# A change to a kernel

A Trainium2 kernel in Tile for eight cores. Each change is traced through the code before it is run; then its result is given, and at the end why.

## The inputs

From the reference program:

~~~python
kernel_name = 'mk_prb_d1_jaxref_r8_58dbd1'
~~~

The reference program's inputs, by name, type and shape, before any split over the cores:

~~~text
L0_attn_x: bfloat16 [16, 512, 128]
L0_attn_ln_g: bfloat16 [128]
L0_attn_ln_b: bfloat16 [128]
L0_attn_Wq: bfloat16 [128, 128]
L0_attn_bq: bfloat16 [128]
L0_attn_Wk: bfloat16 [128, 128]
L0_attn_bk: bfloat16 [128]
L0_attn_Wv: bfloat16 [128, 128]
L0_attn_bv: bfloat16 [128]
L0_ffn_router_w: bfloat16 [8, 128]
L0_ffn_expert_bias: bfloat16 [8]
L0_ffn_w1: bfloat16 [8, 256, 128]
L0_ffn_w3: bfloat16 [8, 256, 128]
L0_ffn_w2: bfloat16 [8, 128, 256]
L0_ffn_sw1: bfloat16 [2, 256, 128]
L0_ffn_sw3: bfloat16 [2, 256, 128]
L0_ffn_sw2: bfloat16 [2, 128, 256]
~~~

## The kernel

This version passes the check below.

~~~python
import ml_dtypes
import numpy as np
from concourse import mybir
import concourse.bass as bass
F32 = mybir.dt.float32
BF = mybir.dt.bfloat16
I32 = mybir.dt.int32
U32 = mybir.dt.uint32
AF = mybir.ActivationFunctionType
ALU = mybir.AluOpType
AX = mybir.AxisListType
EPS = 1e-5
SHIFT = 60.0
SAFE_BOUND = 132.0
NT = 23
def input_shard_spec():
    return {"L0_attn_x": (("core_a", "core_b", "hbm"), None, None)}
def _consts():
    p = np.arange(128)
    ident = np.eye(128)
    blockones = (p[:, None] // 8 == np.arange(16)[None, :]).astype(np.float64)
    sel = np.zeros((128, 64))
    for j in range(4):
        for c in range(9):
            sel[32 * j + c, 16 * j + c] = 1.0
    before = (p[:, None] < p[None, :]).astype(np.float64)
    bfc = np.concatenate([ident, blockones, sel, before], axis=1).astype(ml_dtypes.bfloat16)
    mk = (p[:, None] % 32 // 8 == np.arange(4)[None, :]).astype(np.float32)
    h = np.arange(16)
    spare_row = 32 * (h // 4) + 8 * ((h % 4 + 1) % 4)
    place = np.zeros((128, 4, 128))
    spare = np.zeros((128, 4))
    for i in h:
        place[i, i % 4, spare_row[i]] = 1.0
        spare[spare_row[i], i % 4] = 1.0
    bfc = np.concatenate([bfc, place.reshape(128, 512).astype(ml_dtypes.bfloat16)], axis=1)
    iota = np.tile(np.arange(8, dtype=np.float32)[None, :], (128, 1))
    e = np.arange(8)
    before8 = np.tile((e[None, :] < e[:, None]).astype(np.float32).reshape(1, 64), (128, 1))
    iota24 = np.tile(np.arange(24, dtype=np.float32)[None, :], (128, 1))
    fc = np.concatenate(
        [mk, iota, np.eye(128), spare, 1.0 - spare, before8, iota24], axis=1
    ).astype(np.float32)
    return bfc, fc
def kernel(tc, ins, outs):
    nc = tc.nc
    out = outs[0]
    x = ins["L0_attn_x"]
    bfc_np, fc_np = _consts()
    bfc_d = nc.inline_tensor(bfc_np, name="bf_consts")
    fc_d = nc.inline_tensor(fc_np, name="f_consts")
    xs_d = nc.dram_tensor("xs_dram", [128 * NT, 128], BF)
    y_d = nc.dram_tensor("y_dram", [128 * NT, 128], F32)
    with tc.sbuf_pool(name="sb", bufs=1) as sb, tc.sbuf_pool(name="work", bufs=2) as wk, tc.sbuf_pool(
        name="pp", bufs=16
    ) as pp, tc.psum_pool(name="psS", bufs=3) as psS, tc.psum_pool(name="psB", bufs=1) as psB:
        x_sb = sb.tile([128, 2, 4, 128], BF, name="x_sb")
        for b in range(2):
            nc.sync.dma_start(out=x_sb[:, b], in_=x[b].rearrange("(p j) d -> p j d", p=128))
        bfc = sb.tile([128, 848], BF, name="bfc")
        nc.scalar.dma_start(out=bfc[:, 0:208], in_=bfc_d[:, 0:208])
        fc = sb.tile([128, 236], F32, name="fc")
        ident, blk, sel = bfc[:, 0:128], bfc[:, 128:144], bfc[:, 144:208]
        before = bfc[:, 208:336]
        before8, iota24 = fc[:, 148:212], fc[:, 212:236]
        place = bfc[:, 336:848].rearrange("p (g m) -> p g m", g=4)
        spare, kept = fc[:, 140:144], fc[:, 144:148]
        kmask, iota8, identf = fc[:, 0:4], fc[:, 4:12], fc[:, 12:140]
        w1s = sb.tile([128, 4, 128], BF, name="w1s")
        w3s = sb.tile([128, 4, 128], BF, name="w3s")
        w2s = sb.tile([128, 2, 2, 128], BF, name="w2s")
        wcat = sb.tile([128, 3, 16, 128], BF, name="wcat")
        gg = sb.tile([128, 6, 2, 512], BF, name="gg")
        w2r = gg[:, 0:2].rearrange("p g a t -> p (g a t)").rearrange("p (a e d) -> p a e d", a=2, d=128)
        wt = sb.tile([128, 6, 4, 3, 2, 128], BF, name="wt")
        wts = [wt[:, g] for g in range(6)]
        xrT = sb.tile([128, 2, 512], BF, name="xrT")
        wqkv = sb.tile([128, 3, 128], BF, name="wqkv")
        def tload(dst, src):
            nc.sync.dma_start(out=dst, in_=src, transpose=True)
        tload(w1s[:].rearrange("p t h -> p (t h)"), ins["L0_ffn_sw1"].rearrange("e h d -> (e h) d"))
        for i, n in enumerate(("L0_attn_Wq", "L0_attn_Wk", "L0_attn_Wv")):
            nc.sync.dma_start(out=wqkv[:, i], in_=ins[n][:, :])
        tload(xrT[:].rearrange("p b t -> p (b t)"), x.rearrange("b t d -> (b t) d"))
        nc.sync.dma_start(out=fc[:], in_=fc_d[:, :])
        nc.sync.dma_start(out=bfc[:, 208:336], in_=bfc_d[:, 208:336])
        def late_loads():
            tload(wcat[:, 0].rearrange("p t h -> p (t h)"), ins["L0_ffn_w1"].rearrange("e h d -> (e h) d"))
            tload(wcat[:, 1].rearrange("p t h -> p (t h)"), ins["L0_ffn_w3"].rearrange("e h d -> (e h) d"))
            tload(w2r.rearrange("p a e d -> p a (e d)"), ins["L0_ffn_w2"].rearrange("e d h -> (e d) h"))
            for a in range(2):
                nc.sync.dma_start(out=wcat[:, 2].rearrange("p (e a) d -> p a e d", a=2)[:, a], in_=w2r[:, a])
            nc.sync.dma_start(out=bfc[:, 336:848], in_=bfc_d[:, 336:848])
        def small_loads():
            tload(w3s[:].rearrange("p t h -> p (t h)"), ins["L0_ffn_sw3"].rearrange("e h d -> (e h) d"))
            tload(w2s[:].rearrange("p a e d -> p a (e d)"), ins["L0_ffn_sw2"].rearrange("e d h -> (e d) h"))
        vecs = sb.tile([128, 3], BF, name="vecs")
        for i, n in enumerate(("L0_attn_ln_g", "L0_attn_ln_b", "L0_attn_bq")):
            nc.gpsimd.dma_start(out=vecs[:, i : i + 1], in_=ins[n][:].rearrange("(p o) -> p o", o=1))
        bv = sb.tile([128, 128], BF, name="bv")
        nc.gpsimd.dma_start(
            out=bv[:], in_=ins["L0_attn_bv"][:].rearrange("(o p) -> o p", o=1).to_broadcast([128, 128])
        )
        rw_n = sb.tile([8, 128], BF, name="rw_n")
        nc.gpsimd.dma_start(out=rw_n[:], in_=ins["L0_ffn_router_w"][:, :])
        eb = sb.tile([128, 8], BF, name="eb")
        nc.gpsimd.dma_start(
            out=eb[:], in_=ins["L0_ffn_expert_bias"][:].rearrange("(o p) -> o p", o=1).to_broadcast([128, 8])
        )
        epsc = sb.tile([128, 1], F32, name="epsc")
        nc.vector.memset(epsc[:, 0:1], EPS)
        onesb = sb.tile([128, 128], BF, name="onesb")
        nc.vector.memset(onesb[:], 1.0)
        kg = sb.tile([128, 4, 2, 512], BF, name="kg")
        vp = sb.tile([128, 2, 4, 16, 32], BF, name="vp")
        def clear_v(b, eng):
            eng.memset(vp[:, b].rearrange("p k h c -> p (k h c)").bitcast(F32), 0.0)
            eng.memset(vp[:, b, :, :, 8:9], 1.0)
        clear_v(0, nc.vector)
        warm = sb.tile([128, 2], F32, name="warm")
        nc.scalar.activation(warm[:, 0:1], epsc[:, 0:1], AF.Sqrt)
        bc = lambda ap, sh: ap.to_broadcast(sh)
        mv = sb.tile([128, 2, 4, 2], F32, name="mv")
        rs = sb.tile([128, 2, 2, 4], F32, name="rs")
        xn = sb.tile([128, 2, 4, 128], BF, name="xn")
        xb = sb.tile([128, 2, 4, 128], BF, name="xb")
        xnT = sb.tile([128, 2, 512], BF, name="xnT")
        xaT = sb.tile([128, 2, 512], BF, name="xaT")
        sts = sb.tile([128, 2, 4, 6], F32, name="sts")
        def stat(b, j):
            nc.vector.bn_stats(sts[:, b, j], x_sb[:, b, j])
        def aggr(b, j):
            nc.vector.bn_aggr(mv[:, b, j], sts[:, b, j])
        ve = sb.tile([128, 2, 2, 4], F32, name="ve")
        mhalf = sb.tile([128, 8], F32, name="mhalf")
        nc.vector.memset(mhalf[:], -0.5)
        def var_eps(b, kind):
            if kind:
                nc.vector.tensor_scalar(ve[:, b, 1], mv[:, b, :, 1], 1.0 + EPS, EPS * EPS, ALU.mult, ALU.add)
            else:
                nc.vector.tensor_scalar(ve[:, b, 0], mv[:, b, :, 1], EPS, None, ALU.add)
        def rstd_pow(out_, in_):
            nc.gpsimd.tensor_tensor(out_, in_, mhalf[:, 0 : in_.shape[1]], ALU.pow)
        nmr = sb.tile([128, 3, 4], F32, name="nmr")
        def norm_rows(b, kind, js=range(4)):
            dst = (xn, xb)[kind]
            for j in js:
                rstd = rs[:, b, kind, j : j + 1]
                if b == 0 and kind:
                    nc.vector.tensor_scalar(
                        dst[:, b, j], x_sb[:, b, j], mv[:, b, j, 0:1], rstd, ALU.subtract, ALU.mult
                    )
                else:
                    nc.gpsimd.tensor_scalar(
                        dst[:, b, j], x_sb[:, b, j], rstd, nmr[:, kind if b else 2, j : j + 1], ALU.mult, ALU.add
                    )
        tps = {}
        def norm_t(b, kind, tag):
            tp = tps[b, kind] = bank(tag, BF, "tp")
            for j in range(4):
                nc.tensor.transpose(tp[:, j * 128 : j * 128 + 128], (xn, xb)[kind][:, b, j], ident)
        def norm_evac(b, kind):
            if kind == 0:
                nc.vector.tensor_copy(xnT[:, b], tps[b, 0][:])
            else:
                nc.vector.tensor_scalar(xaT[:, b], tps[b, 1][:], vecs[:, 0:1], vecs[:, 1:2], ALU.mult, ALU.add)
        def bank(tag, dtype=F32, name="bk"):
            return (psS if tag == "S" else psB).tile([128, 512], dtype, name=name, tag=tag)
        ggs = sb.tile([128, 2, 4, 512], BF, name="ggs")
        def shared_h1(b, pair):
            hp = psS.tile([128, 2, 512], F32, name="hp", tag="S")
            u = 2 * pair
            for i in range(2):
                nc.tensor.matmul(hp[:, i], lhsT=w1s[:, u + i], rhs=xnT[:, b], start=True, stop=True)
            nc.scalar.activation(ggs[:, b, u : u + 2], hp[:], AF.Silu)
        def shared_h3(b, u, tag):
            h3 = bank(tag, name="h3")
            nc.tensor.matmul(h3[:], lhsT=w3s[:, u], rhs=xnT[:, b], start=True, stop=True)
            nc.vector.tensor_tensor(ggs[:, b, u], h3[:], ggs[:, b, u], ALU.mult)
        base = sb.tile([128, 2, 4, 128], F32, name="base")
        def shared_w2(b, tag, qts=range(4)):
            fp = bank(tag, name="fp")
            for qt in qts:
                for u in range(4):
                    nc.tensor.matmul(
                        fp[:, qt * 128 : qt * 128 + 128],
                        lhsT=ggs[:, b, u, qt * 128 : qt * 128 + 128],
                        rhs=w2s[:, u % 2, u // 2],
                        start=(u == 0),
                        stop=(u == 3),
                    )
            bv_ = base[:, b, qts.start : qts.stop].rearrange("p q d -> p (q d)")
            xv = (base if b else x_sb)[:, b, qts.start : qts.stop].rearrange("p q d -> p (q d)")
            nc.vector.tensor_tensor(bv_, fp[:, 128 * qts.start : 128 * qts.stop], xv, ALU.add)
        s_u = sb.tile([128, 2, 8], U32, name="s_u")
        wch = sb.tile([128, 2, 8], F32, name="wch")
        ek = sb.tile([1, 24], I32, name="ek")
        xgT = sb.tile([128, 6, 4, 128], BF, name="xgT")
        ysb = sb.tile([128, 2, 512], F32, name="ysb")
        yg = wcat[:, 0:2].rearrange("p m u d -> p (m u d)").bitcast(F32).rearrange("p (t c d) -> p t c d", t=8, c=2)
        def tiles(g):
            return range(4 * g, min(4 * g + 4, NT))
        def blank():
            nc.sync.dma_start(
                out=xs_d[:, :].rearrange("(p a) d -> p (a d)", p=128),
                in_=vp[:].rearrange("p b k h c -> p (b k h c)")[:, 0 : 128 * NT],
            )
        sent = []
        def dispatch(t):
            for c in range(2):
                i = nc.gpsimd.indirect_dma_start(
                    out=xs_d[:, :],
                    out_offset=bass.IndirectOffsetOnAxis(ap=s_u[:, c, t : t + 1], axis=0),
                    in_=xn[:, t // 4, t % 4],
                    in_offset=None,
                )
                for o in sent:
                    tc.declare_no_dep(i.ins, o.ins, reason="every (token, choice) has a slot of its own")
                sent.append(i)
        def fetch(ks, engine=mybir.EngineType.SP):
            queue = nc.sync if engine == mybir.EngineType.SP else nc.gpsimd
            for k in ks:
                v = nc.values_load(
                    ek[0:1, k : k + 1],
                    engines=[engine],
                    min_val=0,
                    max_val=14,
                    skip_runtime_bounds_check_because="clamped to 7 and doubled when computed",
                )
                queue.dma_start(out=wt[:, k // 4, k % 4], in_=wcat[:, :, bass.ds(v, 2)])
        def turn(g0, g1):
            a0, a1 = 4 * g0, min(4 * g1, NT)
            nc.sync.dma_start(
                out=xgT[:, g0:g1].rearrange("p g a s -> p (g a s)")[:, 0 : 128 * (a1 - a0)],
                in_=xs_d[128 * a0 : 128 * a1, :],
                transpose=True,
            )
        def routed_h1(g):
            hp = psS.tile([128, 2, 512], F32, name="hp", tag="S")
            w = 128 * len(tiles(g))
            for h in range(2):
                for i, k in enumerate(tiles(g)):
                    nc.tensor.matmul(
                        hp[:, h, 128 * i : 128 * i + 128],
                        lhsT=wts[g][:, i, 0, h],
                        rhs=xgT[:, g, i],
                        start=True,
                        stop=True,
                    )
            nc.scalar.activation(gg[:, g, :, 0:w], hp[:, :, 0:w], AF.Silu)
        def routed_h3(g, h, tag):
            h3 = bank(tag, name="h3")
            w = 128 * len(tiles(g))
            for i, k in enumerate(tiles(g)):
                nc.tensor.matmul(
                    h3[:, 128 * i : 128 * i + 128], lhsT=wts[g][:, i, 1, h], rhs=xgT[:, g, i], start=True, stop=True
                )
            nc.vector.tensor_tensor(gg[:, g, h, 0:w], h3[:, 0:w], gg[:, g, h, 0:w], ALU.mult)
        def routed_w2(g, tag):
            yp = bank(tag, name="y")
            n = len(tiles(g))
            for i, k in enumerate(tiles(g)):
                for h in range(2):
                    nc.tensor.matmul(
                        yp[:, 128 * i : 128 * i + 128],
                        lhsT=gg[:, g, h, 128 * i : 128 * i + 128],
                        rhs=wts[g][:, i, 2, h],
                        start=(h == 0),
                        stop=(h == 1),
                    )
            ys = ysb[:, g % 2]
            nc.vector.tensor_copy(ys[:, 0 : 128 * n], yp[:, 0 : 128 * n])
            nc.sync.dma_start(
                out=y_d[512 * g : 512 * g + 128 * n, :].rearrange("(a p) d -> p a d", p=128),
                in_=ys[:, 0 : 128 * n].rearrange("p (a d) -> p a d", d=128),
            )
        def collect(t):
            for c in range(2):
                nc.gpsimd.indirect_dma_start(
                    out=yg[:, t, c],
                    out_offset=None,
                    in_=y_d[:, :],
                    in_offset=bass.IndirectOffsetOnAxis(ap=s_u[:, c, t : t + 1], axis=0),
                )
        def combine(t):
            for c in range(2):
                bt = base[:, t // 4, t % 4]
                prev = x_sb[:, 1, t % 4] if t >= 4 and c == 0 else bt
                nc.vector.scalar_tensor_tensor(bt, yg[:, t, c], wch[:, c, t : t + 1], prev, ALU.mult, ALU.add)
        qT = sb.tile([128, 2, 512], BF, name="qT")
        qx = sb.tile([128, 3, 2, 512], BF, name="qx")
        kT = sb.tile([128, 2, 512], BF, name="kT")
        kc = sb.tile([128, 2, 512], BF, name="kc")
        nkb = sb.tile([128, 2], F32, name="nkb")
        def QG(g, b, cols, r):
            return qT[r, b, cols] if g == 0 else qx[r, g - 1, b, cols]
        ps = {}
        bqs = sb.tile([128, 1], F32, name="bqs")
        def q_part(b, tag):
            pq = bank(tag, name="pq")
            nc.tensor.matmul(pq[:], lhsT=wqkv[:, 0], rhs=xaT[:, b], start=True, stop=True)
            ps["q", b] = pq
        def q_evac(b):
            if b == 0:
                nc.scalar.activation(qT[:, b], ps["q", b][:], AF.Identity, bias=bqs[:], scale=8.0**-0.5)
            else:
                nc.vector.tensor_scalar(qT[:, b], ps["q", b][:], vecs[:, 2:3], 8.0**-0.5, ALU.add, ALU.mult)
        def q_copies(b):
            nc.sync.dma_start(out=qx[:, 0, b], in_=qT[:, b])
            nc.sync.dma_start(out=qx[:, 1:3, b], in_=qT[:, b].unsqueeze(1).to_broadcast([128, 2, 512]))
        def k_part(b, tag):
            pk = bank(tag, name="pk")
            nc.tensor.matmul(pk[:], lhsT=wqkv[:, 1], rhs=xaT[:, b], start=True, stop=True)
            ps["k", b] = pk
        def k_evac(b):
            nc.vector.tensor_scalar(
                kT[:, b], ps["k", b][:], 1.0, 0.0, ALU.mult, ALU.add, accum_out=nkb[:, b : b + 1]
            )
            nc.vector.tensor_scalar(nkb[:, b : b + 1], nkb[:, b : b + 1], -1.0 / 512, None, ALU.mult)
        def k_centre(b):
            eng = nc.vector
            eng.tensor_scalar(kc[:, b], kT[:, b], 1.0, nkb[:, b : b + 1], ALU.mult, ALU.add)
        def k_mask(b, gs, parts=(slice(0, 512),)):
            for g in gs:
                if b or g == 0:
                    for cols in parts:
                        nc.vector.tensor_scalar(
                            kg[:, g, b, cols], kT[:, b, cols], nkb[:, b : b + 1], kmask[:, g : g + 1], ALU.add, ALU.mult
                        )
                else:
                    nc.gpsimd.tensor_scalar(kg[:, g, b], kc[:, b], kmask[:, g : g + 1], 0.0, ALU.mult, ALU.add)
        def v_part(b, tag):
            pv = psB.tile([128, 4, 128], F32, name="pv", tag=tag)
            for kt in range(4):
                nc.tensor.matmul(
                    pv[:, kt], lhsT=xaT[:, b, kt * 128 : kt * 128 + 128], rhs=wqkv[:, 2], start=True, stop=True
                )
            ps["v", b] = pv
        def v_evac(b):
            nc.vector.tensor_tensor(
                vp[:, b, :, :, 0:8],
                ps["v", b][:].rearrange("p k (h d) -> p k h d", d=8),
                bc(bv[:].rearrange("p (h d) -> p h d", d=8).unsqueeze(1), [128, 4, 16, 8]),
                ALU.add,
            )
        rt = {}
        def router_a(tag):
            rp = bank(tag, BF, "rp")
            nc.tensor.transpose(rp[:, 0:8], rw_n[:], ident[0:8, 0:8])
            rt["rwT"] = sb.tile([128, 8], BF, name="rwT")
            nc.vector.tensor_copy(rt["rwT"][:], rp[:, 0:8])
        def router_mm(tag):
            rwT = rt["rwT"]
            lp = rt["lp"] = psB.tile([128, 9, 8], F32, name="lp", tag=tag)
            for t in range(8):
                lhs = xrT[:, t // 4].rearrange("d (p j) -> d j p", j=4)[:, t % 4]
                nc.tensor.matmul(lp[:, t], lhsT=lhs, rhs=rwT[:], start=True, stop=True)
            nc.tensor.matmul(lp[:, 8], lhsT=onesb[:], rhs=rwT[:], start=True, stop=True)
        def router_steps():
            lp = rt["lp"]
            S = [128, 8, 8]
            ls = sb.tile([128, 9, 8], F32, name="ls")
            nc.vector.tensor_copy(ls[:], lp[:])
            yield
            lg = sb.tile(S, F32, name="lg")
            t1 = sb.tile(S, F32, name="t1")
            mu = mv[:].rearrange("p b j s -> p (b j) s")[:, :, 0:1]
            nc.vector.tensor_tensor(t1[:], bc(mu, S), bc(ls[:, 8:9], S), ALU.mult)
            yield
            nc.vector.tensor_tensor(lg[:], ls[:, 0:8], t1[:], ALU.subtract)
            yield
            nc.vector.tensor_tensor(
                lg[:].rearrange("p (b j) e -> p b j e", b=2),
                lg[:].rearrange("p (b j) e -> p b j e", b=2),
                bc(rs[:, :, 0].unsqueeze(3), [128, 2, 4, 8]),
                ALU.mult,
            )
            yield
            nc.vector.tensor_tensor(lg[:], lg[:], bc(eb[:].unsqueeze(1), S), ALU.add)
            yield
            mx = sb.tile(S, F32, name="mx")
            ix = sb.tile(S, U32, name="ix")
            for t in range(8):
                nc.vector.max(mx[:, t], lg[:, t])
            yield
            df = rt["df"] = sb.tile([128, 8], F32, name="df")
            nc.vector.tensor_tensor(df[:], mx[:, :, 0], mx[:, :, 1], ALU.subtract)
            for t in range(8):
                nc.vector.max_index(ix[:, t], mx[:, t], lg[:, t])
            yield
            oh = sb.tile([128, 2, 8, 8], F32, name="oh")
            iota = iota8.unsqueeze(1)
            nc.vector.tensor_tensor(oh[:, 0], bc(iota, S), bc(ix[:, :, 0:1], S), ALU.is_equal)
            nc.vector.tensor_tensor(oh[:, 1], bc(iota, S), bc(ix[:, :, 1:2], S), ALU.is_equal)
            m = sb.tile([128, 64], BF, name="m")
            flat = lambda ap: ap.rearrange("p t e -> p (t e)")
            nc.vector.tensor_tensor(m[:], flat(oh[:, 0]), flat(oh[:, 1]), ALU.add)
            yield
            rk = bank(rt["tag"], name="rk")
            nc.tensor.matmul(rk[:, 64:72], lhsT=onesb[:], rhs=m[:, 0:8], start=True, stop=False, skip_group_check=True)
            for t in range(1, 8):
                nc.tensor.matmul(
                    rk[:, 64:72], lhsT=onesb[:], rhs=m[:, 8 * t : 8 * t + 8], start=False, stop=(t == 7),
                    skip_group_check=True,
                )
            nc.tensor.matmul(rk[:, 0:64], lhsT=before, rhs=m[:], start=True, stop=False, skip_group_check=True)
            for t in range(1, 8):
                nc.tensor.matmul(
                    rk[:, 8 * t : 64], lhsT=onesb[:], rhs=m[:, 0 : 64 - 8 * t], start=False, stop=(t == 7),
                    skip_group_check=True,
                )
            nq = sb.tile([128, 8], F32, name="nq")
            nc.vector.tensor_scalar(nq[:], rk[:, 64:72], 1.0 / 128, None, ALU.mult)
            yield
            c88 = sb.tile(S, F32, name="c88")
            nc.vector.tensor_tensor(c88[:], bc(iota8.unsqueeze(1), S), bc(nq[:].unsqueeze(2), S), ALU.is_lt)
            te = sb.tile([128, 8], F32, name="te")
            nc.vector.tensor_reduce(te[:], c88[:], op=ALU.add, axis=AX.X)
            yield
            b88 = before8.rearrange("p (e f) -> p e f", e=8)
            nc.vector.tensor_tensor(c88[:], b88, bc(te[:].unsqueeze(1), S), ALU.mult)
            tb = sb.tile([128, 8], F32, name="tb")
            nc.vector.tensor_reduce(tb[:], c88[:], op=ALU.add, axis=AX.X)
            yield
            sl = sb.tile(S, F32, name="sl")
            rk3 = rk[:, 0:64].rearrange("p (t e) -> p t e", e=8)
            nc.vector.scalar_tensor_tensor(sl[:], bc(tb[:].unsqueeze(1), S), 128.0, rk3, ALU.mult, ALU.add)
            nc.vector.tensor_tensor(
                oh[:].rearrange("p c t e -> p c (t e)"),
                oh[:].rearrange("p c t e -> p c (t e)"),
                bc(flat(sl[:]).unsqueeze(1), [128, 2, 64]),
                ALU.mult,
            )
            sf = sb.tile([128, 16], F32, name="sf")
            nc.vector.tensor_reduce(sf[:], oh[:].rearrange("p c t e -> p (c t) e"), op=ALU.add, axis=AX.X)
            yield
            nc.vector.tensor_copy(s_u[:].rearrange("p c t -> p (c t)"), sf[:])
            yield
            ee = sb.tile([1, 8], F32, name="ee")
            nc.vector.tensor_tensor(ee[:], tb[0:1], te[0:1], ALU.add)
            ce = sb.tile([1, 24, 8], F32, name="ce")
            E8 = [1, 24, 8]
            nc.vector.tensor_tensor(ce[:], bc(ee[:].unsqueeze(1), E8), bc(iota24[0:1].unsqueeze(2), E8), ALU.is_le)
            ef = sb.tile([1, 24], F32, name="ef")
            nc.vector.tensor_reduce(ef[:], ce[:], op=ALU.add, axis=AX.X)
            nc.vector.tensor_scalar(ek[:], ef[:], 7.0, 2.0, ALU.min, ALU.mult)
            yield
        def router_th():
            th = rt["th"] = sb.tile([128, 8], F32, name="th")
            nc.scalar.activation(th[:], rt["df"][:], AF.Tanh, scale=0.5)
        def router_weights():
            th = rt["th"]
            nc.vector.tensor_scalar(wch[:, 0], th[:], 0.5, 0.5, ALU.mult, ALU.add)
            nc.vector.tensor_scalar(wch[:, 1], th[:], -0.5, 0.5, ALU.mult, ALU.add)
        yall = sb.tile([128, 2, 4, 4, 4, 8], F32, name="yall")
        flag = sb.tile([1, 2], I32, name="flag")
        sq = gg[:, 5]
        bd = {}
        def squares(b):
            eng = nc.vector if b else nc.gpsimd
            eng.tensor_tensor(sq[:, 0], qT[:, b], qT[:, b], ALU.mult)
            nc.vector.tensor_tensor(sq[:, 1], kc[:, b], kc[:, b], ALU.mult)
        def bound_mm(tag):
            np_ = bank(tag, name="np")[:, 0:128].rearrange("p (t i h) -> p t i h", t=4, i=2)
            for t in range(4):
                for i in range(2):
                    nc.tensor.matmul(
                        np_[:, t, i], lhsT=sq[:, i, t * 128 : t * 128 + 128], rhs=blk, start=True, stop=True
                    )
            bd["np"] = np_
        def bound_a():
            bd["nm"] = wk.tile([128, 32], F32, name="nm")
            nc.vector.tensor_reduce(bd["nm"][:], bd["np"].rearrange("p t i h -> p (i h) t"), op=ALU.max, axis=AX.X)
        def bound_b(tag):
            tp = bank(tag, name="nmT")[0:32, 0:128]
            nc.tensor.transpose(tp, bd["nm"][:], identf)
            bd["cm"] = wk.tile([32, 1], F32, name="cm32")
            nc.vector.tensor_reduce(bd["cm"][:], tp, op=ALU.max, axis=AX.X)
        def bound_c(tag, b):
            rp = bank(tag, name="rowp")[0:1, 0:32]
            nc.tensor.matmul(rp, lhsT=bd["cm"][:], rhs=identf[0:32, 0:32], start=True, stop=True)
            row = wk.tile([1, 32], F32, name="row")
            nc.vector.tensor_copy(row[:], rp)
            nc.vector.tensor_tensor(row[:, 0:16], row[:, 0:16], row[:, 16:32], ALU.mult)
            bm = wk.tile([1, 1], F32, name="bm")
            nc.vector.tensor_reduce(bm[:], row[:, 0:16], op=ALU.max, axis=AX.X)
            nc.vector.tensor_scalar(flag[:, b : b + 1], bm[:], SAFE_BOUND * SAFE_BOUND, None, ALU.is_le)
        cmx = sb.tile([128, 4, 16], F32, name="cmx")
        cmb = sb.tile([128, 4, 16], BF, name="cmb")
        cmt = sb.tile([16, 4, 128], BF, name="cmt")
        def true_max(b):
            for h in range(16):
                j, g = h // 4, h % 4
                r = slice(32 * j, 32 * j + 32)
                for qt in range(4):
                    s2 = bank("m0", name="s2")
                    nc.tensor.matmul(
                        s2[:], lhsT=QG(g, b, slice(128 * qt, 128 * qt + 128), r), rhs=kg[r, g, b], start=True, stop=True
                    )
                    nc.vector.tensor_reduce(cmx[:, qt, h : h + 1], s2[:], op=ALU.max, axis=AX.X)
            nc.vector.tensor_scalar(cmb[:], cmx[:], -1.0, SHIFT, ALU.mult, ALU.add)
            cp = bank("m0", BF, "cmp")[0:16, :].rearrange("h (q t) -> h q t", q=4)
            for qt in range(4):
                nc.tensor.transpose(cp[:, qt], cmb[:, qt], ident)
            nc.vector.tensor_copy(cmt[:], cp)
            for g in range(4):
                nc.vector.tensor_scalar(kg[:, g, b], kg[:, g, b], spare[:, g : g + 1], None, ALU.add)
                pl = bank("m0", name="pl")
                nc.tensor.matmul(
                    pl[:], lhsT=place[0:16, g], rhs=cmt[:].rearrange("h q t -> h (q t)"), start=True, stop=True
                )
                qd = qT[:, b] if g == 0 else qx[:, g - 1, b]
                nc.vector.scalar_tensor_tensor(qd, qd, kept[:, g : g + 1], pl[:], ALU.mult, ALU.add)
        outt = sb.tile([128, 2, 4, 4, 4, 8], BF, name="outt")
        ptiles, avt = {}, {}
        groups = [(b, qh, g) for b in range(2) for qh in range(2) for g in range(4)]
        def halves(G, kp):
            i = G - 12
            return i // 2, 2 * (i % 2) + kp
        def scores_half(G, kp, split):
            qp, g = halves(G, kp)
            ss = [psS.tile([128, 2, 4, 2, 64], F32, name="s", tag="S") for _ in range(2)]
            for jps in ((1,), (0,)) if split else ((0, 1),):
                for kt in range(4):
                    for jp in jps:
                        for j in (2 * jp, 2 * jp + 1):
                            r = slice(32 * j, 32 * j + 32)
                            nc.tensor.matmul(
                                ss[j // 2][:, j % 2, kt],
                                lhsT=kg[r, g, 1, kt * 128 : kt * 128 + 128],
                                rhs=QG(g, 1, slice(256, 512), r).rearrange("r (q p) -> r q p", q=2)[
                                    :, :, 64 * qp : 64 * qp + 64
                                ],
                                start=True,
                                stop=True,
                            )
                for jp in jps:
                    p = ptiles[G, kp, jp] = pp.tile([128, 2, 4, 128], BF, name="p")
                    sv = ss[jp][:].rearrange("k j t q p -> k j t (q p)")
                    for js in (slice(0, 1), slice(1, 2)) if (G, kp, jp) == (15, 1, 1) else (slice(0, 2),):
                        nc.scalar.activation(p[:, js], sv[:, js], AF.Exp, bias=-SHIFT)
        def redo_scores(G, kp):
            b, qh, g = groups[G]
            for j in range(4):
                r = slice(32 * j, 32 * j + 32)
                s1 = bank("m0", name="s1")
                for k2 in range(2):
                    kt = 2 * kp + k2
                    nc.tensor.matmul(
                        s1[:, 256 * k2 : 256 * k2 + 256],
                        lhsT=kg[r, g, b, kt * 128 : kt * 128 + 128],
                        rhs=QG(g, b, slice(qh * 256, qh * 256 + 256), r),
                        start=True,
                        stop=True,
                    )
                p = ptiles[G, kp, j // 2][:, j % 2].rearrange("k t q -> k (t q)")
                nc.scalar.activation(p, s1[:], AF.Exp, bias=-SHIFT)
        def scores(G, kp, split=False):
            b, qh, g = groups[G]
            if G >= 12:
                scores_half(G, kp, split)
                return
            ss = [psS.tile([128, 2, 2, 256], F32, name="s", tag="S") for _ in range(2)]
            for jps in ((0,), (1,)) if split else ((0, 1),):
                for k2 in range(2):
                    kt = 2 * kp + k2
                    for jp in jps:
                        for j in (2 * jp, 2 * jp + 1):
                            r = slice(32 * j, 32 * j + 32)
                            nc.tensor.matmul(
                                ss[j // 2][:, j % 2, k2],
                                lhsT=kg[r, g, b, kt * 128 : kt * 128 + 128],
                                rhs=QG(g, b, slice(qh * 256, qh * 256 + 256), r),
                                start=True,
                                stop=True,
                            )
                for jp in jps:
                    ptiles[G, kp, jp] = pp.tile([128, 2, 2, 256], BF, name="p")
                    nc.scalar.activation(ptiles[G, kp, jp][:], ss[jp][:], AF.Exp, bias=-SHIFT)
        def weighted(G, kp, jps=(0, 1)):
            b, qh, g = groups[G]
            if kp == 0 and 0 in jps:
                avt[G] = psB.tile([128, 512], F32, name="av", tag="m0")
            av = avt[G]
            if G >= 12:
                g = halves(G, kp)[1]
                for kt in range(4):
                    for jp in jps:
                        for i in range(2):
                            j = 2 * jp + i
                            nc.tensor.matmul(
                                av[32 * j : 32 * j + 32, 128 * kp : 128 * kp + 128],
                                lhsT=vp[:, 1, kt, 4 * j + g],
                                rhs=ptiles[G, kp, jp][:, i, kt],
                                start=(kt == 0),
                                stop=(kt == 3),
                                skip_group_check=True,
                            )
                return
            for k2 in range(2):
                kt = 2 * kp + k2
                for jp in jps:
                    for i in range(2):
                        j = 2 * jp + i
                        nc.tensor.matmul(
                            av[32 * j : 32 * j + 32, 0:256],
                            lhsT=vp[:, b, kt, 4 * j + g],
                            rhs=ptiles[G, kp, jp][:, i, k2],
                            start=(kt == 0),
                            stop=(kt == 3),
                            skip_group_check=True,
                        )
        avss = {}
        def av_evac(G, cols=slice(0, 256)):
            avss[G] = wk.tile([128, 256], BF, name="avs")
            nc.vector.tensor_copy(avss[G][:, cols], avt[G][:, cols])
        def finish_half(G, tag, kps=(0, 1)):
            qp, g = halves(G, kps[0])
            n = len(kps)
            r = slice(64 * qp, 64 * qp + 64)
            ypb = psB.tile([128, 512], F32, name="yp", tag=tag)
            yp = ypb[r, 0 : 128 * n].rearrange("p (k q c) -> p k q c", k=n, q=2)
            for i, kp in enumerate(kps):
                for q in range(2):
                    c = 128 * kp + 64 * q
                    nc.tensor.matmul(yp[:, i, q], lhsT=avss[G][:, c : c + 64], rhs=sel, start=True, stop=True)
            normalize(ypb, r, g, n)
        def normalize(ypb, r, g, n, between=None):
            yp = ypb[r, 0 : 128 * n].rearrange("p (k j c) -> p k j c", k=n, c=16)
            rc = wk.tile([128, 2, 8], F32, name="rch")
            nc.vector.reciprocal(rc[r, 0:n], yp[:, :, :, 8])
            if between:
                between()
            nc.vector.tensor_tensor(
                yall[r, 1, 2:4].rearrange("p q j g d -> p g (q j) d")[:, g : g + n],
                yp[:, :, :, 0:8],
                bc(rc[r, 0:n].unsqueeze(3), [r.stop - r.start, n, 8, 8]),
                ALU.mult,
            )
        def weighted_direct(ypb, kp, jp):
            for j in (2 * jp, 2 * jp + 1):
                for q in range(2):
                    c = 64 * q + 16 * j
                    for kt in range(4):
                        nc.tensor.matmul(
                            ypb[64:128, c : c + 16],
                            lhsT=ptiles[15, kp, jp][:, j % 2, kt, 64 * q : 64 * q + 64],
                            rhs=vp[:, 1, kt, 4 * j + 2 + kp, 0:16],
                            start=(kt == 0),
                            stop=(kt == 3),
                        )
        def finish(G, tag="m1"):
            if G >= 12:
                finish_half(G, tag)
                return
            b, qh, g = groups[G]
            avs = avss.pop(G)
            ypb = psB.tile([128, 512], F32, name="yp", tag=tag)
            yp = ypb[:, 0:128].rearrange("p (q j c) -> p q j c", q=2, j=4)
            for q in range(2):
                nc.tensor.matmul(
                    yp[:, q].rearrange("p j c -> p (j c)"),
                    lhsT=avs[:, q * 128 : q * 128 + 128],
                    rhs=sel,
                    start=True,
                    stop=True,
                )
            rc = wk.tile([128, 2, 4], F32, name="rc")
            nc.vector.reciprocal(rc[:], yp[:, :, :, 8])
            qs = slice(2 * qh, 2 * qh + 2)
            nc.vector.tensor_tensor(
                yall[:, b, qs, :, g], yp[:, :, :, 0:8], bc(rc[:].unsqueeze(3), [128, 2, 4, 8]), ALU.mult
            )
        def last_add(qp, g0, g1):
            r = slice(64 * qp, 64 * qp + 64)
            merge = lambda ap: ap[r, 1, 2:4].rearrange("p q j g d -> p (q j) (g d)")[:, :, 8 * g0 : 8 * g1]
            nc.vector.tensor_tensor(
                merge(outt),
                merge(yall),
                base[r, 1, 2:4].rearrange("p q (j e) -> p (q j) e", j=4)[:, :, 8 * g0 : 8 * g1],
                ALU.add,
            )
        every = sb.tile([128, 4, 8, 256], BF, name="every")
        def send(c, r=slice(0, 128)):
            b, qh = c // 2, c % 2
            qs = slice(2 * qh, 2 * qh + 2)
            src = outt[r, b, qs].rearrange("p q j g d -> p (q j g d)")
            if c < 3:
                nc.vector.tensor_tensor(
                    src,
                    yall[:, b, qs].rearrange("p q j g d -> p (q j g d)"),
                    base[:, b, qs].rearrange("p q d -> p (q d)"),
                    ALU.add,
                )
            got = every[r, c]
            name = "s%d_%d" % (c, r.start)
            with tc.collective(replica_groups=[list(range(8))], shared_outs=[got], sems=1, stream=name) as cc:
                (recv,) = cc.sems
                inc = cc.remote_dma_broadcast_einops(got, src, remote_sem=recv, repeat="R p f -> S p R f")
                cc.wait_inc(recv, inc, acquire=[got])
            ov = out.rearrange("(r b) (p h f) d -> b h p r (f d)", b=2, p=128, h=2)[b, qh, r]
            half = ov.shape[0] // 2
            for h in (slice(0, half), slice(half, 2 * half)):
                nc.sync.dma_start(out=ov[h], in_=got[h])
        def send_last():
            rs_ = [slice(64, 88), slice(88, 128)]
            src = [outt[r, 1, 2:4].rearrange("p q j g d -> p (q j g d)") for r in rs_]
            got = [every[r, 3] for r in rs_]
            with tc.collective(replica_groups=[list(range(8))], shared_outs=got, sems=2, stream="last") as cc:
                incs = [
                    cc.remote_dma_broadcast_einops(g, s, remote_sem=sem, repeat="R p f -> S p R f")
                    for g, s, sem in zip(got, src, cc.sems)
                ]
                for g, inc, sem in zip(got, incs, cc.sems):
                    cc.wait_inc(sem, inc, acquire=[g])
            for g, r, queue in zip(got, rs_, (nc.scalar, nc.sync)):
                ov = out.rearrange("(r b) (p h f) d -> b h p r (f d)", b=2, p=128, h=2)[1, 1, r]
                queue.dma_start(out=ov, in_=g)
        E = mybir.EngineType
        A, B = "m0", "m1"
        with tc.manual_schedule(engines={E.PE, E.Activation, E.DVE, E.Pool, E.SP}):
            def keep_warm(n, pool, tag):
                wm = pool.tile([128, 512], F32, name="wm", tag=tag)
                for i in range(n):
                    nc.tensor.matmul(
                        wm[:].rearrange("p (a c) -> p a c", a=4),
                        lhsT=onesb[:],
                        rhs=onesb[:].unsqueeze(1).to_broadcast([128, 4, 128]),
                        start=True,
                        stop=True,
                    )
            keep_warm(10, psS, "S")
            clear_v(1, nc.gpsimd)
            blank()
            small_loads()
            stat(0, 0)
            for j in range(1, 4):
                stat(0, j)
                aggr(0, j - 1)
            aggr(0, 3)
            var_eps(0, 0)
            var_eps(0, 1)
            merged = lambda t, b: t[:, b].rearrange("p k j -> p (k j)")
            nc.scalar.activation(merged(rs, 0), merged(ve, 0), AF.Sqrt)
            nc.scalar.activation(warm[:, 1:2], warm[:, 0:1], AF.Exp)
            nc.vector.tensor_scalar(bqs[:], vecs[:, 2:3], 8.0**-0.5, None, ALU.mult)
            stat(1, 0)
            nc.vector.reciprocal(merged(rs, 0), merged(rs, 0))
            norm_rows(0, 1)
            norm_t(0, 1, A)
            norm_evac(0, 1)
            k_part(0, A)
            q_part(0, B)
            k_evac(0)
            q_evac(0)
            q_copies(0)
            k_mask(0, (0,), (slice(0, 256),))
            late_loads()
            scores(0, 0, True)
            k_mask(0, (0,), (slice(256, 512),))
            k_centre(0)
            squares(0)
            nc.vector.scalar_tensor_tensor(
                nmr[:, 2], rs[:, 0, 0], -1.0, mv[:, 0, :, 0], ALU.mult, ALU.mult
            )
            k_mask(0, (1,))
            stat(1, 1)
            stat(1, 2)
            aggr(1, 0)
            stat(1, 3)
            aggr(1, 1)
            aggr(1, 2)
            aggr(1, 3)
            var_eps(1, 0)
            var_eps(1, 1)
            rstd_pow(merged(rs, 1), merged(ve, 1))
            scores(0, 1)
            router_a(B)
            bound_mm(A)
            bound_a()
            router_mm(B)
            bound_b(A)
            scores(1, 0)
            rt["tag"] = B
            R = router_steps()
            step = lambda: next(R)
            step()
            bound_c(A, 0)
            step()
            nc.vector.scalar_tensor_tensor(
                nmr[:, 0:2], rs[:, 1], -1.0, bc(mv[:, 1, :, 0].unsqueeze(1), [128, 2, 4]), ALU.mult, ALU.mult
            )
            step()
            step()
            k_mask(0, (2, 3))
            norm_rows(0, 0)
            norm_rows(1, 0)
            norm_rows(1, 1)
            step()
            v_part(0, A)
            step()
            step()
            scores(1, 1)
            step()
            scores(2, 0)
            v_evac(0)
            step()
            step()
            scores(2, 1)
            router_th()
            def redo_if_unsafe(b, spec):
                v = nc.values_load(flag[0:1, b : b + 1], min_val=0, max_val=1)
                with tc.If(v == 0):
                    true_max(b)
                    for G in spec:
                        for kp in range(2):
                            redo_scores(G, kp)
            redo_if_unsafe(0, (0, 1, 2))
            def av(G):
                weighted(G, 0)
                weighted(G, 1)
                av_evac(G)
            def items():
                tags = [B, A]
                for g in range(6):
                    for h in range(2):
                        routed_h3(g, h, tags[0])
                        tags.reverse()
                        yield
                    if g:
                        routed_w2(g - 1, tags[0])
                        tags.reverse()
                        yield
                routed_w2(5, tags[0])
                yield
            I = items()
            item = lambda n: [next(I) for _ in range(n)]
            scores(3, 0)
            step()
            step()
            step()
            for t in range(8):
                dispatch(t)
            av(0)
            norm_t(1, 1, B)
            norm_evac(1, 1)
            scores(3, 1)
            finish(0, B)
            step()
            router_weights()
            fetch(range(12))
            for g in (0, 2, 4):
                turn(g, g + 2)
            fetch(range(12, 20), E.Pool)
            av(1)
            scores(4, 0)
            k_part(1, B)
            k_evac(1)
            scores(4, 1)
            finish(1, A)
            q_part(1, B)
            q_evac(1)
            q_copies(1)
            fetch(range(20, NT))
            k_mask(1, (0,))
            scores(5, 0)
            av(2)
            k_mask(1, (1,))
            k_centre(1)
            scores(5, 1)
            finish(2, B)
            squares(1)
            av(3)
            scores(6, 0)
            norm_t(0, 0, B)
            norm_evac(0, 0)
            k_mask(1, (2,))
            scores(6, 1)
            finish(3, B)
            av(4)
            bound_mm(B)
            bound_a()
            scores(7, 0)
            bound_b(B)
            finish(4, A)
            k_mask(1, (3,))
            scores(7, 1)
            bound_c(B, 1)
            av(5)
            shared_h1(0, 0)
            shared_h1(0, 1)
            redo_if_unsafe(1, ())
            finish(5, B)
            av(6)
            routed_h1(0)
            routed_h1(1)
            finish(6, B)
            norm_t(1, 0, A)
            norm_evac(1, 0)
            shared_h3(0, 0, B)
            routed_h1(2)
            shared_h1(1, 0)
            shared_h3(0, 1, A)
            item(1)
            shared_h1(1, 1)
            item(1)
            routed_h1(3)
            item(2)
            routed_h1(4)
            item(1)
            routed_h1(5)
            item(1)
            scores(8, 0)
            item(3)
            scores(8, 1)
            item(3)
            scores(9, 0)
            item(3)
            scores(9, 1)
            item(3)
            v_part(1, B)
            v_evac(1)
            for t in range(5):
                collect(t)
            scores(10, 0)
            av(7)
            shared_h3(0, 2, B)
            scores(10, 1)
            finish(7, B)
            av(8)
            shared_h3(0, 3, B)
            scores(11, 0)
            finish(8, B)
            av(9)
            shared_w2(0, B, range(0, 2))
            scores(11, 1)
            finish(9, B)
            av(10)
            shared_w2(0, B, range(2, 4))
            combine(0)
            scores(12, 0)
            finish(10, B)
            av(11)
            combine(1)
            send(0)
            collect(5)
            collect(6)
            scores(12, 1)
            finish(11, A)
            shared_h3(1, 0, B)
            combine(2)
            scores(13, 0)
            av(12)
            shared_h3(1, 1, B)
            combine(3)
            send(1)
            collect(7)
            scores(13, 1)
            finish(12, A)
            shared_h3(1, 2, B)
            combine(4)
            scores(14, 0)
            av(13)
            shared_h3(1, 3, B)
            combine(5)
            scores(14, 1)
            finish(13, A)
            shared_w2(1, B, range(0, 2))
            combine(6)
            combine(7)
            send(2)
            scores(15, 0)
            av(14)
            shared_w2(1, B, range(2, 4))
            scores(15, 1)
            last_add(0, 0, 4)
            send(3, slice(0, 64))
            last = slice(64, 128)
            yp2 = psB.tile([128, 512], F32, name="yp2", tag=B)
            weighted_direct(yp2, 0, 0)
            weighted_direct(yp2, 0, 1)
            finish_half(14, A)
            yp3 = psS.tile([128, 512], F32, name="yp3", tag="S")
            weighted_direct(yp3, 1, 0)
            weighted_direct(yp3, 1, 1)
            normalize(yp2, last, 2, 1, between=lambda: last_add(1, 0, 2))
            normalize(yp3, last, 3, 1, between=lambda: last_add(1, 2, 3))
            last_add(1, 3, 4)
            send_last()
~~~

## The check

Each version is built for the chip and then run in the instruction-level simulator with its race detector on. The run must end, and the outputs must be finite and agree with the reference within bounds. A version can fail by a data race, a semaphore race, a deadlock, NaN or inf, wrong values, a read of memory that it has not written, or a refusal by the build. The simulator fills memory that was never written with NaN and refuses most reads of bytes that still belong to an earlier tile. Tile gives a tile its slot at its first write; tiles of one tag take their slots in the order in which the code first writes them, while other ready work may be reordered; a deadlock over slots is found when the kernel is built.

## Change 1, to the kernel above

~~~diff
--- before.py
+++ after.py
@@ -875,6 +875,8 @@
             norm_t(0, 0, B)
             norm_evac(0, 0)
             k_mask(1, (2,))
+            v_part(1, A)
+            v_evac(1)
             scores(6, 1)
             finish(3, B)
             av(4)
@@ -884,6 +886,8 @@
             bound_b(B)
             finish(4, A)
             k_mask(1, (3,))
+            norm_t(1, 0, B)
+            norm_evac(1, 0)
             scores(7, 1)
             bound_c(B, 1)
             av(5)
@@ -895,8 +899,6 @@
             routed_h1(0)
             routed_h1(1)
             finish(6, B)
-            norm_t(1, 0, A)
-            norm_evac(1, 0)
             shared_h3(0, 0, B)
             routed_h1(2)
             shared_h1(1, 0)
@@ -918,8 +920,6 @@
             item(3)
             scores(9, 1)
             item(3)
-            v_part(1, B)
-            v_evac(1)
             for t in range(5):
                 collect(t)
             scores(10, 0)
@@ -941,37 +941,37 @@
             scores(12, 0)
             finish(10, B)
             av(11)
+            shared_h3(1, 0, B)
             combine(1)
             send(0)
             collect(5)
             collect(6)
             scores(12, 1)
             finish(11, A)
-            shared_h3(1, 0, B)
+            shared_h3(1, 1, B)
             combine(2)
             scores(13, 0)
             av(12)
-            shared_h3(1, 1, B)
+            shared_h3(1, 2, B)
             combine(3)
             send(1)
             collect(7)
             scores(13, 1)
             finish(12, A)
-            shared_h3(1, 2, B)
+            shared_h3(1, 3, B)
             combine(4)
             scores(14, 0)
             av(13)
-            shared_h3(1, 3, B)
+            shared_w2(1, B, range(0, 2))
             combine(5)
+            send(2)
             scores(14, 1)
             finish(13, A)
-            shared_w2(1, B, range(0, 2))
+            shared_w2(1, B, range(2, 4))
             combine(6)
-            combine(7)
-            send(2)
             scores(15, 0)
             av(14)
-            shared_w2(1, B, range(2, 4))
+            combine(7)
             scores(15, 1)
             last_add(0, 0, 4)
             send(3, slice(0, 64))
~~~

### Trace

1. The diff, hunk by hunk.
   - Hunk 1: adds `v_part(1, A)` and `v_evac(1)` before `scores(6, 1)`. Touches PSUM tag m0, `xaT[:, 1]`, `vp[:, 1]`.
   - Hunk 2: adds `norm_t(1, 0, B)` and `norm_evac(1, 0)` before `scores(7, 1)`. Touches tag m1, `xn[:, 1]`, `xnT[:, 1]`.
   - Hunk 3: removes the later `norm_t(1, 0, A)` pair.
   - Hunk 4: removes the later `v_part(1, B)` pair.
   - Hunk 5: each `shared_h3(1, u, B)` moves one place earlier. `shared_w2(1, B, range(0, 2))` moves ahead of `combine(5)`, and `send(2)` comes right after it. `shared_w2(1, B, range(2, 4))` moves ahead of `combine(6)`, and `combine(7)` moves after `av(14)`. Touches tag m1, `ggs[:, 1]`, `base[:, 1]`, `every[:, 2]`.

2. Hunk 1, slots. Could the single m0 slot still be occupied? Its previous user is `av(3)`, which ends in `nc.vector.tensor_copy(avss[G][:, cols], avt[G][:, cols])`. The next is `av(4)`, coded after `v_evac(1)`. No tile stays live across another, so the slot closes.

3. Hunk 1, data. `xaT[:, 1]` is written by `norm_evac(1, 1)` after `av(0)`, long before. `vp[:, 1]` is first filled by `clear_v(1, nc.gpsimd)`. `blank()` reads 2944 of the 4096 elements, so it reaches into `vp[:, 1]`; Tile records that read, and `v_evac(1)` has to wait for it. The first attention reader of `vp[:, 1]` is `weighted(8, 0)`, later than both positions.

4. Hunk 2. `xn[:, 1]` comes from `norm_rows(1, 0)` before `v_part(0, A)`. On m1, `bound_b(B)` is emptied by its reduce into `bd["cm"]`, an SBUF tile, so `bound_c(B, 1)` still has its operand. `norm_evac(1, 0)` empties the bank before `bound_c` takes it. Nothing named `cm32` is allocated in between either, so no new tile asks for a slot of that tag while `bd["cm"]` waits for `bound_c(B, 1)`.

5. Hunks 3 and 4. Does any reader lose its writer? `shared_h1(1, 0)` reads `xnT[:, 1]`, now written earlier. `true_max(1)` uses `kg`, `qT`, `qx` and m0, touching neither `xnT` nor `vp`. Nothing lost.

6. Hunk 5, the h3 calls. `shared_h3(1, 0, B)` now follows `av(11)`; m1 was last held by `finish(10, B)`, whose normalising read is already coded. `ggs[:, 1, u]` was filled by `shared_h1(1, 0)` and `shared_h1(1, 1)`. The last, u = 3, lands after `finish(12, A)`, ahead of the first `shared_w2(1, ...)`, so all four u are ready.

7. Hunk 5, `base`. For b = 1, `xv = (base if b else x_sb)[:, b, qts.start : qts.stop]`, so `shared_w2(1, ...)` adds onto `base` rather than starting from x. Who writes `base[:, 1, q]` before that? Only `combine(4 + q)`, where `prev = x_sb[:, 1, t % 4] if t >= 4 and c == 0 else bt` starts a fresh sum.
   - q = 0: `combine(4)` is before `scores(14, 0)`; written in time.
   - q = 1: order is `av(13)`, `shared_w2(1, B, range(0, 2))`, `combine(5)`. The add reads columns of `base[:, 1, 1]` that no instruction has written.
   - q = 2: `shared_w2(1, B, range(2, 4))` precedes `combine(6)`; unwritten.
   - q = 3: `combine(7)` is after `av(14)`; unwritten.

8. Could reordering rescue it? Both are `nc.vector` instructions inside `manual_schedule` with DVE listed, and Tile's tracked dependency makes `combine(5)` the later writer after the add's read. `base` is a bufs=1 tile with its own name, so those bytes are never-written SBUF, NaN in the simulator.

9. What follows. `combine(5)` with c = 0 replaces `base[:, 1, 1]` by `x_sb` plus the routed term, so the NaN is overwritten and the shared-expert term is lost for q = 1, 2 and 3. If the run continued, outputs would be finite but wrong through `send(2)`, the final `send(3, ...)` and `send_last()`. The faulty read comes before all of those sends.

10. Remaining sends. `send(2)` reads `yall[:, 1, 0:2]`, finished by `finish(11, A)`, and `base[:, 1, 0:2]` after `combine(5)`; ordered. `combine(7)` has `collect(7)` before it, and `last_add(0, 0, 4)` follows it. No race appears here.

11. Forecast. The moves of v, norm and h3 hold. The deciding fault is certain on every schedule: `shared_w2(1, B, range(0, 2))` reads `base[:, 1, 1]` before its first write by `combine(5)`. The unwritten read is met first, and the lost shared term would show as wrong values only later.

Verdict before the run: it reads memory that it has not written, or goes out of bounds (chance of passing: 2 in 100).

### Result

The version read memory that it had not written, or went out of bounds.

~~~text
concourse.bass_interp.WorkerFailure: Worker process crashed during simulation: 1 (exit code 1), 2 (exit code 1), 3 (exit code 1), 4 (exit code 1), 5 (exit code 1), 6 (exit code 1), 7 (exit code 1), 8 (exit code 1)
Worker 1 raised RuntimeError: Attempt to read data for sbuf tensor base_162 (id: 37) accessed memory that's partially uninitialized
(The other workers' errors are in this exception's `raised`, and on stderr.)
~~~

## Trying a fix

Step 7 found this fault: Worker 1's unwritten `base_162` (id: 37) is `base`, read by the add in `shared_w2(1, B, range(0, 2))`. The repair supplies `combine(5)` before that call and, for the same slip, `combine(6)` and `combine(7)` before the second call.

~~~diff
--- before.py
+++ after.py
@@ -963,14 +963,14 @@
             scores(14, 0)
             av(13)
+            combine(5)
             shared_w2(1, B, range(0, 2))
-            combine(5)
             send(2)
             scores(14, 1)
             finish(13, A)
+            combine(6)
+            combine(7)
             shared_w2(1, B, range(2, 4))
-            combine(6)
             scores(15, 0)
             av(14)
-            combine(7)
             scores(15, 1)
             last_add(0, 0, 4)
~~~

Each quarter of `base[:, 1]` now starts from `x_sb` plus the routed terms before the shared sum is added, and `send(2)` follows both for quarters 0 and 1. `collect(7)` still precedes `combine(7)`. Tag m1 gains no overlapping tile. The remaining risk is a fault in the earlier v and norm moves that the unwritten read hid; their slots and operands look closed, so a pass is likely. Chance of passing: 91 in 100.

The patched version passed the check.

The run confirms that the reordered calls pass the check; the patched version was not run on a chip. The patch cures the fault. It gives up `combine(7)` after `av(14)`; the early v, norm and h3 moves, the earlier `shared_w2(1, ...)` calls and the early `send(2)` stay, none tested alone. Splitting the second `shared_w2` call by quarter, with `combine(6)` still ahead of q = 2 and only q = 3 after a late `combine(7)`, is another place to mend (not run).

## Why change 1 failed

An accumulator's first write has to precede every read that adds onto it, slice by slice. Before the change each `shared_w2(1, ...)` half followed both of its combines. By the code a chip would be harmed (not run): the add takes leftover bytes, then `combine(5)` to `combine(7)` overwrite with `x_sb` plus the routed term, so the shared expert is lost for q = 1, 2 and 3.

The trace in hindsight. Step 7 decided it by walking q = 0 to 3 through the new order, and it holds. Step 9 says "The faulty read comes before all of those sends", which holds for the first faulty read and the sends it lists. Its list of wrong outputs agrees with the code too: `send(2)` carries q = 0 and 1, and the other two carry q = 2 and 3. The message names the tensor and no instruction, so that the first half's add made the read rests on the code order. The slot moves of the other hunks pass together in the patched version, which keeps them; no run tested one alone.

To carry over. When moving additions into a shared accumulator, find which call starts the sum instead of adding to it, and check for every slice that it still runs first.
